# A change to a kernel

A Trainium2 kernel in raw Bass. Each change is traced through the code before it is run; then its result is given, and at the end why.

## The inputs

From the reference program:

~~~python
kernel_name = 'mk_recurrent_d1_jaxref_r8_4da4af'
~~~

The reference program's inputs, by name, type and shape:

~~~text
L0_attn_x: float32 [8, 512, 128]
L0_attn_Wkqv: float32 [4, 128, 384]
L0_attn_Wm1: float32 [4, 128, 256]
L0_attn_bm1: float32 [4, 256]
L0_attn_Wm2: float32 [4, 128, 128]
L0_attn_bm2: float32 [4, 128]
L0_attn_gn_g: float32 [4, 128]
L0_attn_gn_b: float32 [4, 128]
L0_attn_Wf1: float32 [4, 128, 256]
L0_attn_bf1: float32 [4, 256]
L0_attn_Wf2: float32 [4, 256, 128]
L0_attn_bf2: float32 [4, 128]
L0_attn_ln_g: float32 [4, 128]
L0_attn_ln_b: float32 [4, 128]
L0_ffn_gate_w: float32 [128, 8]
L0_ffn_w1: float32 [8, 128, 512]
L0_ffn_b1: float32 [8, 512]
L0_ffn_w2: float32 [8, 512, 128]
L0_ffn_b2: float32 [8, 128]
~~~

## The kernel

This version passes the check below. Parts that the changes do not touch are left out, as marked.

~~~python
import concourse.bass as bass
from concourse import mybir
from contextlib import ExitStack
def retention_moe_kernel(nc, x, Wkqv, Wm1, bm1, Wm2, bm2, gn_g, gn_b, Wf1, bf1, Wf2, bf2, ln_g, ln_b,
                         gate_w, w1, b1, w2, b2, row_floor, out):
    f32 = mybir.dt.float32
    i32 = mybir.dt.int32
    u32 = mybir.dt.uint32
    ALU = mybir.AluOpType
    ACT = mybir.ActivationFunctionType
    AX = mybir.AxisListType.X
    B, S, D = x.shape
    L = Wkqv.shape[0]
    E, FF = w1.shape[0], w1.shape[2]
    P = 128
    C = S // P
    KF = FF // P
    NT = B * C
    TOK = B * S
    SLOT_TILES = (TOK + E * (P - 1)) // P
    H1 = D + 1
    ROW = D + 2
    EPS = 1e-5
    TILE_LAG = 3
    TURN_TILES = SLOT_TILES // (L - 1)
    TILES = SLOT_TILES + TILE_LAG
    assert D == P and SLOT_TILES % (L - 1) == 0 and KF == C and TURN_TILES == 13
    x_slots = nc.dram_tensor("x_slots", [TILES * P, ROW], f32, kind="Internal").ap()
    y_rows = nc.dram_tensor("y_rows", [TOK + TILES * P, D], f32, kind="Internal").ap()
    ctx = ExitStack()
    with ctx:
        def sb(name, shape, dt=f32):
            return ctx.enter_context(nc.sbuf_tensor(name, shape, dt))
        def sem(name):
            return ctx.enter_context(nc.semaphore(name))
        pair = ctx.enter_context(nc.psum_tensor("pair", [P, 2, 512], f32))
        bank = {k: ctx.enter_context(nc.psum_tensor(f"bank{k}", [P, 512], f32)) for k in range(2, 8)}
# ... lines 38 to 43 left out
        moe_b1 = sb("moe_b1", [P, E, FF])
# ... lines 45 to 52 left out
        NPAR = 9
# ... lines 54 to 58 left out
        f1_l = sb("f1_l", [P, 2 * D])
# ... lines 60 to 65 left out
        before = sb("before", [P, P])
# ... lines 67 to 81 left out
        y_sb = sb("y_sb", [P, S])
        G_sb = sb("G_sb", [P, 2, S])
# ... lines 84 to 103 left out
        NROWS = 10 * L
# ... lines 105 to 112 left out
        TE = NT * E
# ... lines 114 to 141 left out
        xtT = sb("xtT", [P, P])
        h_in = sb("h_in", [P, FF])
# ... lines 144 to 166 left out
        pe_g, pe_a, pe_w2, pe_gn, pe_f1 = sem("pe_g"), sem("pe_a"), sem("pe_w2"), sem("pe_gn"), sem("pe_f1")
# ... lines 168 to 173 left out
        gn_done, y_done, G_done = sem("gn_done"), sem("y_done"), sem("G_done")
# ... lines 175 to 179 left out
        pe_xt, xtT_done, pe_h, hb_done, h_done = sem("pe_xt"), sem("xtT_done"), sem("pe_h"), sem("hb_done"), sem("h_done")
# ... lines 181 to 185 left out
        def need(eng, s, v):
            if not isinstance(v, int) or v > 0:
                eng.wait_ge(s, v)
        def alone(eng, s, v):
            eng.wait_ge(s, v)
            if not isinstance(v, int):
                eng.sem_inc(passed, 1)
        def steps(eng, step, turns, width, lag):
            for t in range(width):
                step(0, t)
            with eng.Fori(1, turns) as l:
                for t in range(width):
                    step(l, t)
            for t in range(lag):
                step(turns, t)
        def at(l, t, late, width, count):
            b, l = (t - late) % width, l + (t - late) // width
            if isinstance(l, int) and (l < 0 or l * width + b >= count):
                return None
            return l * width + b, b, l
        LB = L * B
        LAG = 3
        EARLY, LATE, LATER, LAST = range(4)
        TURNS = [[LATE] if t in (0, 3, 5) else [EARLY, LATE] for t in range(B)]
        assert sum(map(len, TURNS)) == TURN_TILES
        def turn(l, t, place):
            if isinstance(l, int) and (l == 0 or l >= L):
                if l == 0 and t == B - 1 and place != EARLY:
                    j = place - LATE
                    return j, TURN_TILES - TILE_LAG + j
                return None
            if place not in TURNS[t]:
                return None
            k = sum(map(len, TURNS[:t])) + TURNS[t].index(place)
            return (l - 1) * TURN_TILES + TILE_LAG + k, k
        def turns_before(l, t, place):
            if isinstance(l, int) and l == 0:
                return max(0, place - LATE) if t == B - 1 else 0
            if isinstance(l, int) and l >= L:
                return TILES
            k = sum(map(len, TURNS[:t])) + sum(p < place for p in TURNS[t])
            return (l - 1) * TURN_TILES + TILE_LAG + k
        def expert(eng, loaded, j, k, behind):
            if behind == TILE_LAG and k >= 2:
                return loaded[k - 2]
            e = eng.value_load(tile_e[0:1, bass.ds(j - behind, 1)], min_val=0, max_val=E - 1)
            if behind == 1:
                loaded[k] = e
            return e
        def first_turns(j):
            return isinstance(j, int) and j < TILE_LAG
        def buffer_of(k):
            return k % 4 if k < 12 else 4
        def used_before(l, k):
            return (l - 1) * (3 if k < 12 else 1) + (k // 4 if k < 12 else 0)
        @block.sync
        def _(sp):
            def load_x(b):
                sp.dma_start(x_sb[:, b * C:(b + 1) * C, :],
                             x[b].rearrange("(c p) d -> p c d", p=P)).then_inc(x_in[b], 16)
# ... lines 246 to 273 left out
            sp.wait_ge(filled_out, 32)
            sp.dma_start(moe_b1[:, :, :], b1.partition_broadcast(P)).then_inc(bias1_in, 16)
            sp.wait_ge(scattered, 16 * NT)
            def load_tile(j, k):
                if not isinstance(j, int):
                    alone(sp, pe_xt, j - TILE_LAG + 1)
                q = buffer_of(k)
                sp.dma_start(xt[q][:, :], x_slots[bass.ds(j * P, P), :]).then_inc(xt_in[q], 16)
            for j in range(TILE_LAG):
                load_tile(j, TURN_TILES - TILE_LAG + j)
# ... lines 284 to 289 left out
            for q in range(5):
                sp.wait_ge(yt_out[q], 16 * (1 + used_before(L, q if q < 4 else 12)))
            sp.wait_ge(pe_h, TILES - 1)
            for b in range(B):
# ... lines 294 to 301 left out
        def _(pool):
# ... lines 303 to 319 left out
            pool.iota(iota_e[:, :], pattern=[[1, E]], base=-E, channel_multiplier=0,
                      allow_small_or_imprecise_dtypes=True).then_inc(ids_made, 1)
            pool.iota(tile_at[:, :], pattern=[[1, TILES]], base=0, channel_multiplier=0,
                      allow_small_or_imprecise_dtypes=True).then_inc(ids_made, 1)
            pool.iota(filled[:, :], pattern=[[P, NT]], base=0, channel_multiplier=0,
                      allow_small_or_imprecise_dtypes=True).then_inc(ids_made, 1)
            def ln_pow(k, b):
                pool.wait_ge(ln_var, k + 1)
                pool.tensor_tensor(ln_rs[:, b % 2, :], ln_ve[:, b % 2, :], half_neg[:, :], ALU.pow)\
                    .then_inc(ln_rstd, 1)
# ... lines 330 to 332 left out
            def set_m(l):
                need(pool, pe_q, (l + 1) * B)
                pool.tensor_copy(m_l[:, :], next_m[:, l, :]).then_inc(m_set, 1)
            def set_w(l):
                need(pool, pe_a, l * B)
                need(pool, th_done, l * B)
                need(pool, gg_done, l * B)
                need(pool, act_done, l * B)
                pool.tensor_copy(par[:, GATE_B:VAL_B + 1], all_par[:, l, GATE_B:VAL_B + 1])
                pool.tensor_copy(w_l[:, :], all_w[:, l, :]).then_inc(w_set, 1)
            def set_w2(l):
                need(pool, pe_w2, l * B)
                need(pool, gn_affine, l * B)
                pool.tensor_copy(w2_l[:, :], all_w2[:, l, :])
                pool.tensor_copy(par[:, W2_B:GN_B + 1], all_par[:, l, W2_B:GN_B + 1]).then_inc(w2_set, 1)
            def set_f1(l):
                need(pool, G_done, l * B * 2)
                pool.tensor_copy(par[:, F_B:F_B + 2], all_par[:, l, F_B:F_B + 2])
                pool.tensor_copy(f1_l[:, :], all_f1[:, l, :]).then_inc(f1_set, 1)
            def set_f2(l):
                need(pool, pe_z, l * B)
                pool.tensor_copy(f2_l[:, :, :], all_f2[:, l, :, :]).then_inc(f2_set, 1)
            def set_ln(l):
                need(pool, hT_done, l * B)
                need(pool, htok_done, l * B)
                pool.tensor_copy(par[:, LN_G:LN_B + 1], all_par[:, l, LN_G:LN_B + 1])
                pool.tensor_copy(lg_l[:, :], all_lg[:, l, :])
                pool.tensor_copy(lb_l[:, :], all_lb[:, l, :]).then_inc(ln_set, 1)
# ... lines 361 to 365 left out
            pool.wait_ge(ln_in, 32)
            def scatter(first, last):
                for k in range(first, last):
                    pool.indirect_dma_start(x_slots[:, :], bass.IndirectOffsetOnAxis(ap=pos[:, k:k + 1], axis=0),
                                            xn[:, k, :], None).then_inc(scattered, 16)
            def step(l, t):
                first = isinstance(l, int) and l == 0
                ends = isinstance(l, int) and l == L
                if not ends and t in (1, 2):
                    (set_w2 if t == 1 else set_f2)(l)
                if w := at(l, t, 3, B, LB):
                    n, b, _ = w
                    if b == 0:
                        pool.wait_ge(ln_set, w[2] + 1)
                    pool.wait_ge(z_done, n + 1)
                    pool.tensor_tensor(hg[:, :, :], zhat[:, b % 2, :, :],
                                       lg_l[:, :].unsqueeze(1).broadcast_to([P, C, D]), ALU.mult)\
                        .then_inc(hg_done, 1)
                    pool.wait_ge(hg_done, n + 1)
                    pool.tensor_tensor(htok[:, b * C:(b + 1) * C, 0:D], hg[:, :, :],
                                       lb_l[:, :].unsqueeze(1).broadcast_to([P, C, D]), ALU.add)\
                        .then_inc(htok_done, 1)
                tile_rows(l, t, EARLY)
                if first and t >= 2:
                    if t == 2:
                        pool.wait_ge(route_done, 1)
                        pool.wait_ge(filled_out, 32)
                    scatter(NT * (t - 2) // (B - 2), NT * (t - 1) // (B - 2))
                if not ends and t in (0, 1, 2, B - 1):
                    {0: set_w, 1: set_f1, 2: set_ln, B - 1: set_m}[t](l)
                tile_rows(l, t, LATE)
                if w := at(l, t, 1, B, LB):
                    pool.wait_ge(gn_var, w[0] + 1)
                    pool.tensor_tensor(gn_rs[:, :], gn_ve[:, :], half_neg[:, 0:1], ALU.pow).then_inc(gn_rstd, 1)
                if w := at(l, t, 2, B, LB):
                    ln_pow(w[0] + B, w[1])
                if w := at(l, t, 1, B, LB):
                    n, b, _ = w
                    pool.wait_ge(gn_done, n + 1)
                    pool.tensor_tensor(y_sb[:, :], gn_sb[:, :], hT[:, b, :], ALU.add).then_inc(y_done, 1)
            def tile_rows(l, t, place):
                w = turn(l, t, place)
                if w is None or first_turns(w[0]):
                    return
                j, k = w
                q = buffer_of(k)
                pool.wait_ge(yt_out[q], 16 * (1 + used_before(l, k)))
                pool.tensor_copy(tile_ids[q][:, :], slot_ids[:, bass.ds(j - TILE_LAG, 1)]).then_inc(ids_set, 1)
                alone(pool, ids_set, j - TILE_LAG + 1)
                alone(pool, yt_done, j - TILE_LAG + 1)
                pool.indirect_dma_start(y_rows[:, :], bass.IndirectOffsetOnAxis(ap=tile_ids[q][:, :], axis=0),
                                        yt[q][:, :], None).then_inc(yt_out[q], 16)
            pool.tensor_copy(m_l[:, :], next_m[:, L - 1, :]).then_inc(m_set, 1)
            for t in range(B):
# ... lines 420 to 424 left out
            for q in range(5):
                pool.indirect_dma_start(y_rows[:, :], bass.IndirectOffsetOnAxis(ap=tile_ids[q][:, :], axis=0),
                                        yt[q][:, :], None).then_inc(yt_out[q], 16)
            pool.wait_ge(ids_in, 16)
            with pool.Fori(1, L) as l:
# ... lines 430 to 439 left out
            for b in range(B):
                pool.wait_ge(e_s, b + 1)
                pool.tensor_tensor(x_sb[:, b * C:(b + 1) * C, :], x_sb[:, b * C:(b + 1) * C, :],
                                   u_sb[:, :, :] if b % 2 else A_sb[:, :, :], ALU.add).then_inc(e_o, 1)
        @block.scalar
        def _(act):
# ... lines 446 to 449 left out
            def ln_apply(k, b, dst, src, done):
                act.wait_ge(ln_shift, k + 1)
                for c in range(C):
                    last = act.activation(dst(c), src(c), ACT.Identity, bias=ln_nb[:, b % 2, c:c + 1],
                                          scale=ln_rs[:, b % 2, c:c + 1])
                last.then_inc(done, 1)
            for b in range(B + 1):
                if b < L:
                    act.wait_ge(pe_wT, b + 1)
                    need(act, pe_prod, b - 1)
                    act.activation(wT_sb[b % 2], bank[2 + b % 2][:, 0:3 * D], ACT.Copy).then_inc(wT_done, 1)
                if b < B:
                    ln_apply(b, b, lambda c: xn[:, b * C + c, 0:D], lambda c: x_sb[:, b * C + c, :], xn_done)
                if b:
                    act.wait_ge(pe_xT, b)
                    act.activation(hT[:, b - 1, :], pair[:, (b - 1) % 2, :], ACT.Copy).then_inc(xT_done, 1)
            def tile_in(l, t, place):
                w = turn(l, t, place)
                if w is not None and not (isinstance(w[0], int) and w[0] < 2):
                    act.wait_ge(pe_hT, w[0] - 1)
                    act.activation(h_T[:, :], bank[4][:, :], ACT.Copy).then_inc(hT_copied, 1)
            def tile_gelu(l, t, place):
                w = turn(l, t, place)
                if w is not None and not (isinstance(w[0], int) and w[0] < 1):
                    act.wait_ge(hb_done, w[0])
                    act.activation(h_act[:, :], h_in[:, :], ACT.Gelu).then_inc(h_done, 1)
            def step(l, t):
                if w := at(l, t, 0, B, LB):
                    act.wait_ge(pe_q, w[0] + 1)
                    act.activation(q_sb[:, :], pair[:, 0, :], ACT.Copy).then_inc(q_done, 1)
                    if isinstance(l, int) and l == 0 and t == 0:
                        act.wait_ge(r_shift, 1)
                        act.activation(r_a[:, :, :], r_c[:, :, :], ACT.Exp).then_inc(r_exp, 1)
                if w := at(l, t, 3, B, LB):
                    n, b, _ = w
                    need(act, hg_done, n - 1)
                    ln_apply(n + B, b, lambda c: zhat[:, b % 2, c, :], lambda c: bank[7][:, c * D:(c + 1) * D], z_done)
                if w := at(l, t, 1, B, LB):
                    act.wait_ge(pe_g, w[0] + 1)
                    act.activation(th_sb[:, :], bank[3][:, :], ACT.Tanh, bias=par[:, GATE_B:GATE_B + 1],
                                   scale=0.5).then_inc(th_done, 1)
                    act.activation(gg_sb[:, :], bank[3][:, :], ACT.Identity, bias=par[:, GATE_B:GATE_B + 1],
                                   scale=0.5).then_inc(gg_done, 1)
                tile_in(l, t, EARLY)
                if w := at(l, t, 3, B, LB):
                    n, b, _ = w
                    act.wait_ge(pe_zT, n + 1)
                    if b == 0:
                        act.wait_ge(ln_set, w[2] + 1)
                    act.activation(hT[:, b, :], pair[:, 1, :], ACT.Identity, bias=par[:, LN_B:LN_B + 1],
                                   scale=par[:, LN_G:LN_G + 1]).then_inc(hT_done, 1)
                tile_gelu(l, t, EARLY)
                if w := at(l, t, 2, B, LB):
                    for k in range(2):
                        act.wait_ge(pe_f1, w[0] * 2 + k + 1)
                        act.activation(G_sb[:, k, :], bank[4 - k][:, :], ACT.Gelu,
                                       bias=par[:, F_B + k:F_B + k + 1]).then_inc(G_done, 1)
                for place in (LATE, LATER, LAST):
                    tile_in(l, t, place)
                    if place == LATE and (w := at(l, t, 0, B, LB)):
                        act.wait_ge(pe_uT, w[0] + 1)
                        act.activation(uT_sb[:, :], bank[2][:, :], ACT.Copy).then_inc(uT_done, 1)
                    if place == LATE and (w := at(l, t, 1, B, LB)):
                        act.wait_ge(gn_affine, w[0] + 1)
                        act.activation(gn_sb[:, :], bank[6][:, :], ACT.Identity, bias=gn_bi[:, :],
                                       scale=gn_sc[:, :]).then_inc(gn_done, 1)
                    tile_gelu(l, t, place)
            steps(act, step, L, B, LAG)
            for b in range(B):
                act.wait_ge(y_in[b], 16)
                need(act, e_s, b - 1)
                if b == 0:
                    act.wait_ge(e_half, 1)
                for c in range(C):
                    k = b * C + c
                    last = act.activation((th_sb if b % 2 else gg_sb)[:, c * D:(c + 1) * D],
                                          y_tok[:, b, c * D:(c + 1) * D], ACT.Tanh, scale=half_w[:, k:k + 1])
                last.then_inc(e_th, 1)
        @block.vector
        def _(dve):
            loaded = {}
            def ln_stats(k, b, src):
                for c in range(C):
                    last = dve.bn_stats(ln_st[:, b % 2, c, :], src(c))
                last.then_inc(ln_chain, 1)
                alone(dve, ln_chain, 2 * k + 1)
                for c in range(C):
                    last = dve.bn_aggr(ln_mv[:, b % 2, c, :], ln_st[:, b % 2, c, :])
                last.then_inc(ln_chain, 1)
                dve.wait_ge(ln_chain, 2 * k + 2)
                dve.tensor_scalar(ln_ve[:, b % 2, :], ln_mv[:, b % 2, :, 1], EPS, None, ALU.add)\
                    .then_inc(ln_var, 1)
            def ln_shifts(k, b):
                dve.wait_ge(ln_rstd, k + 1)
                dve.scalar_tensor_tensor(ln_nb[:, b % 2, :], ln_mv[:, b % 2, :, 0], -1.0, ln_rs[:, b % 2, :],
                                         ALU.mult, ALU.mult).then_inc(ln_shift, 1)
            bm1T = rowsT[:, R_BM1:R_BM1 + 2 * L].rearrange("p (l k) -> p l k", k=2)
            bf1T = rowsT[:, R_BF1:R_BF1 + 2 * L].rearrange("p (l k) -> p l k", k=2)
            def products(l):
                dve.wait_ge(pe_prod, l + 1)
                src = bank[4 + l % 2]
                dve.tensor_copy(next_m[:, (l - 1) % L, :], src[:, 0:D])
                dve.tensor_copy(all_w[:, l, :], src[:, D:3 * D])
                dve.tensor_tensor(all_par[:, l, F_B:F_B + 2], bf1T[:, l, :], src[:, 3 * D:3 * D + 2],
                                  ALU.subtract).then_inc(prod_done, 1)
            for b in range(B + 1):
# ... lines 556 to 561 left out
                if b == 1:
                    dve.wait_ge(pe_rows, 1)
                    dve.tensor_copy(rowsT[:, :], bank[6][:, 0:NROWS]).then_inc(rows_done, 1)
                    dve.wait_ge(rows_done, 1)
                    dve.tensor_scalar(all_par[:, :, GATE_B], bm1T[:, :, 1], 0.5, None, ALU.mult)
                    dve.tensor_copy(all_par[:, :, VAL_B], bm1T[:, :, 0])
                    dve.tensor_copy(all_par[:, :, W2_B], rowsT[:, R_BM2:R_BM2 + L])
                    dve.tensor_copy(all_par[:, :, GN_G], rowsT[:, R_GG:R_GG + L])
                    dve.tensor_tensor(all_par[:, :, GN_B], rowsT[:, R_GB:R_GB + L], rowsT[:, R_BF2:R_BF2 + L],
                                      ALU.add)
                    dve.tensor_copy(all_par[:, :, LN_G], rowsT[:, R_LG:R_LG + L])
                    dve.tensor_copy(all_par[:, :, LN_B], rowsT[:, R_LB:R_LB + L]).then_inc(par_done, 1)
# ... lines 574 to 576 left out
            def chain(inst):
                inst.then_inc(r_step, 1)
                done[0] += 1
                dve.wait_ge(r_step, done[0])
            def over_e(v):
                return v.unsqueeze(2).broadcast_to([P, NT, E])
            def over_t(v):
                return v.unsqueeze(1).broadcast_to([P, NT, E])
            def choose():
                dve.wait_ge(ids_made, 4)
# ... lines 587 to 595 left out
                dve.wait_ge(r_exp, 1)
                chain(dve.tensor_reduce(r_sum[:, :], r_a[:, :, :], AX, ALU.add))
                chain(dve.reciprocal(weight[:, :], r_sum[:, :]))
                dve.tensor_scalar(half_w[:, :], weight[:, :], 0.5, None, ALU.mult).then_inc(e_half, 1)
            def place():
                dve.wait_ge(pe_prefix, 1)
                prefix = bank[5][:, 0:TE].rearrange("p (t e) -> p t e", e=E)
                total = bank[5][:, TE:2 * TE].rearrange("p (t e) -> p t e", e=E)
                chain(dve.tensor_copy(r_tot[:, :, :], total.rearrange("p t e -> p e t")))
                chain(dve.tensor_tensor_scan(r_cum[:, :, :].rearrange("p e t -> p (e t)"), ones[:, 0:TE],
                                             r_tot[:, :, :].rearrange("p e t -> p (e t)"), 0.0, ALU.mult, ALU.add))
                chain(dve.memset(r_prev[:, :], 0.0))
                chain(dve.tensor_copy(r_prev[:, 1:E], r_cum[:, 0:E - 1, NT - 1]))
                chain(dve.tensor_tensor(r_n[:, :], r_cum[:, :, NT - 1], r_prev[:, :], ALU.subtract))
                chain(dve.tensor_tensor(r_k[:, :, :], r_n[:, :].unsqueeze(2).broadcast_to([P, E, NT]),
                                        filled[:, :].unsqueeze(1).broadcast_to([P, E, NT]), ALU.is_gt))
                chain(dve.tensor_reduce(r_nt[:, :], r_k[:, :, :], AX, ALU.add))
                chain(dve.tensor_tensor_scan(r_end[:, :], ones[:, 0:E], r_nt[:, :], 0.0, ALU.mult, ALU.add))
                chain(dve.tensor_tensor(r_base[:, :], r_end[:, :], r_nt[:, :], ALU.subtract))
                chain(dve.scalar_tensor_tensor(r_base[:, :], r_base[:, :], float(P), r_prev[:, :], ALU.mult, ALU.subtract))
                chain(dve.tensor_tensor(r_lg[:, :, :], r_cum[:, :, :].rearrange("p e t -> p t e"), total, ALU.subtract))
                chain(dve.tensor_tensor(r_lg[:, :, :], r_lg[:, :, :], prefix, ALU.add))
                chain(dve.tensor_tensor(r_lg[:, :, :], r_lg[:, :, :], over_t(r_base[:, :]), ALU.add))
                chain(dve.tensor_tensor(r_lg[:, :, :], r_lg[:, :, :], r_oh[:, :, :], ALU.mult))
                chain(dve.tensor_reduce(posf[:, :], r_lg[:, :, :], AX, ALU.add))
                chain(dve.tensor_copy(pos[:, :], posf[:, :]))
                chain(dve.tensor_tensor(r_te[:, :, :], tile_at[:, :].unsqueeze(2).broadcast_to([P, TILES, E]),
                                        r_end[:, :].unsqueeze(1).broadcast_to([P, TILES, E]), ALU.is_ge))
                chain(dve.tensor_reduce(tile_ef[:, :], r_te[:, :, :], AX, ALU.add))
                dve.tensor_scalar(tile_e[:, :], tile_ef[:, :], float(E - 1), None, ALU.min).then_inc(route_done, 1)
            u_pair = pair[:, :, 0:2 * H1].rearrange("p k (c w) -> p k c w", c=2)
            def step(l, t):
                if w := at(l, t, 0, B, LB):
                    n, b, _ = w
                    dve.wait_ge(pe_S, n + 1)
                    dve.tensor_copy(S_sb[:, 0, :], pair[:, 1, 0:H1]).then_inc(S_part, 1)
                    for c in range(1, C - 1):
                        dve.wait_ge(S_part, n * (C - 2) + c)
                        dve.tensor_tensor(S_sb[:, c, :], pair[:, 1, c * H1:(c + 1) * H1], S_sb[:, c - 1, :], ALU.add)\
                            .then_inc(S_part if c < C - 2 else S_done, 1)
                tile_out(l, t, EARLY)
                if w := at(l, t, 0, B, LB):
                    n, b, _ = w
                    dve.wait_ge(pe_A, n + 1)
                    dve.tensor_tensor(A_sb[:, :, :], pair[:, 0, :].rearrange("p (c i) -> p c i", c=C),
                                      causal[:, :].unsqueeze(1).broadcast_to([P, C, P]), ALU.mult)\
                        .then_inc(A_done, 1)
                if w := at(l, t, 1, B, LB):
                    n, b, _ = w
                    dve.wait_ge(gg_done, n + 1)
                    dve.wait_ge(th_done, n + 1)
                    dve.scalar_tensor_tensor(gate_t[:, :], th_sb[:, :], 1.0, gg_sb[:, :], ALU.add, ALU.mult)\
                        .then_inc(gt_done, 1)
                    dve.wait_ge(gt_done, n + 1)
                    dve.wait_ge(pe_a, n + 1)
                    dve.scalar_tensor_tensor(act_sb[:, :], bank[2][:, :], par[:, VAL_B:VAL_B + 1], gate_t[:, :],
                                             ALU.add, ALU.mult).then_inc(act_done, 1)
                tile_hidden(l, t, EARLY)
                if w := at(l, t, 0, B, LB):
                    n, b, _ = w
# ... lines 656 to 668 left out
                if w := at(l, t, 1, B, LB):
                    n, b, _ = w
                    dve.wait_ge(pe_w2, n + 1)
                    if b == 0:
                        dve.wait_ge(w2_set, w[2] + 1)
                    dve.bn_stats(gs_st[:, :], bank[6][:, :]).then_inc(gs_chain, 1)
                    alone(dve, gs_chain, n * 3 + 1)
                    dve.bn_aggr(gs_mv[:, :], gs_st[:, :]).then_inc(gs_chain, 1)
                    dve.wait_ge(gs_chain, n * 3 + 2)
                    dve.tensor_tensor(gs[:, 0:1], gs_mv[:, 0:1], par[:, W2_B:W2_B + 1], ALU.add).then_inc(gs_chain, 1)
                    dve.wait_ge(gs_chain, n * 3 + 3)
                    dve.scalar_tensor_tensor(gs[:, 1:2], gs[:, 0:1], gs[:, 0:1], gs_mv[:, 1:2], ALU.mult, ALU.add)\
                        .then_inc(gs_done, 1)
                for place_ in (LATE, LATER, LAST):
                    tile_out(l, t, place_)
                    if place_ == LATE and (w := at(l, t, 1, B, LB)):
                        n, b, _ = w
                        dve.wait_ge(pe_gn, n + 1)
                        dve.tensor_copy(gn_m[:, :], bank[3][:, 0:2]).then_inc(gn_chain, 1)
                        dve.wait_ge(gn_chain, n * 4 + 1)
                        dve.scalar_tensor_tensor(gn_nv[:, :], gn_m[:, 0:1], gn_m[:, 0:1], gn_m[:, 1:2],
                                                 ALU.mult, ALU.subtract).then_inc(gn_chain, 1)
                        dve.wait_ge(gn_chain, n * 4 + 2)
                        dve.tensor_scalar(gn_ve[:, :], gn_nv[:, :], -1.0, EPS, ALU.mult, ALU.add).then_inc(gn_var, 1)
                    if place_ == LATE and (w := at(l, t, 2, B, LB)):
                        dve.wait_ge(pe_z, w[0] + 1)
                        ln_stats(w[0] + B, w[1], lambda c: bank[7][:, c * D:(c + 1) * D])
                    if place_ == LATE and (w := at(l, t, 1, B, LB)):
                        n, b, _ = w
                        dve.wait_ge(gn_rstd, n + 1)
# ... lines 699 to 702 left out
                        dve.scalar_tensor_tensor(gn_bi[:, :], gn_d[:, :], gn_sc[:, :], par[:, GN_B:GN_B + 1],
                                                 ALU.mult, ALU.add).then_inc(gn_affine, 1)
                    tile_hidden(l, t, place_)
                    if place_ == LATE and (w := at(l, t, 2, B, LB)):
                        ln_shifts(w[0] + B, w[1])
                if isinstance(l, int) and l == 0 and t < 2:
                    (choose, place)[t]()
            def tile_out(l, t, place_):
                w = turn(l, t, place_)
                if w is None or first_turns(w[0]):
                    return
                j, k = w
                q = buffer_of(k)
                e = expert(dve, loaded, j, k, TILE_LAG)
                bias = moe_b2[:, bass.ds(e, 1), :].rearrange("p a f -> p (a f)")
                dve.wait_ge(yt_out[q], 16 * (1 + used_before(l, k)))
                dve.wait_ge(pe_y, j - TILE_LAG + 1)
                dve.tensor_tensor(yt[q][:, :], bank[5][:, 0:D], bias, ALU.add).then_inc(yt_done, 1)
            def tile_hidden(l, t, place_):
                w = turn(l, t, place_)
                if w is None:
                    return
                j, k = w
                if not (isinstance(j, int) and j < 1):
                    e = expert(dve, loaded, j, k, 1)
                    bias = moe_b1[:, bass.ds(e, 1), :].rearrange("p a f -> p (a f)")
                    if isinstance(j, int) and j == 1:
                        dve.wait_ge(experts_in, 48)
                        dve.wait_ge(bias1_in, 16)
                    need(dve, h_done, j - 1)
                    dve.wait_ge(pe_h, j)
                    dve.tensor_tensor(h_in[:, :], bank[5][:, :], bias, ALU.add).then_inc(hb_done, 1)
                dve.wait_ge(pe_xt, j + 1)
                dve.tensor_copy(xtT[:, :], bank[4][:, 0:P]).then_inc(xtT_done, 1)
            steps(dve, step, L, B, LAG)
            for b in range(B):
                dve.wait_ge(e_th, b + 1)
                f = (th_sb if b % 2 else gg_sb)
                dve.scalar_tensor_tensor(f[:, :], f[:, :], 1.0, y_tok[:, b, :], ALU.add, ALU.mult).then_inc(e_t, 1)
                dve.wait_ge(e_t, b + 1)
                dve.wait_ge(e_sw, b + 1)
                need(dve, e_o, b - 1)
                dve.tensor_tensor((u_sb if b % 2 else A_sb)[:, :, :], f[:, :].rearrange("p (c d) -> p c d", c=C),
                                  sw[:, b * C:(b + 1) * C, 0:D], ALU.mult).then_inc(e_s, 1)
        @block.tensor
        def _(pe):
            mm = nc.tensor.matmul
            loaded = {}
            pe.wait_ge(const_made, 6)
            pe.wait_ge(rows_in, 16 * 8)
            pe.transpose(bank[6][:, 0:NROWS], rows[:, :], ident[0:NROWS, 0:NROWS]).then_inc(pe_rows, 1)
            def weights_T(l):
                need(pe, wT_done, l - 1)
                for j, part in enumerate((1, 0, 2)):
                    last = pe.transpose(bank[2 + l % 2][:, j * D:(j + 1) * D],
                                        wkqv_sb[:, l, part * D:(part + 1) * D], ident[:, :])
                last.then_inc(pe_wT, 1)
            def products(l):
                pe.wait_ge(wT_done, l + 1)
                need(pe, prod_done, l - 1)
                dst, src = bank[4 + l % 2], wT_sb[l % 2]
                mm(dst[:, 0:D], src[:, 0:D], src[:, D:2 * D], start=True, stop=True)
                mm(dst[:, D:3 * D], src[:, 2 * D:3 * D], wm1_sb[:, l, :], start=True, stop=True)
                for k in range(2):
                    last = mm(dst[:, 3 * D + k:3 * D + k + 1], all_f1[:, l, k * D:(k + 1) * D],
                              rowsT[:, R_BF2 + l:R_BF2 + l + 1], start=True, stop=True)
                last.then_inc(pe_prod, 1)
            for b in range(B + 1):
# ... lines 771 to 786 left out
                if b:
# ... lines 788 to 790 left out
                    for c in range(C):
                        k = (b - 1) * C + c
                        last = mm(bank[7][:, k * E:(k + 1) * E], hT[:, b - 1, c * P:(c + 1) * P], gate_sb[:, :],
                                  start=True, stop=True)
                    last.then_inc(pe_gate, 1)
            pe.wait_ge(col_made, 2)
            pe.wait_ge(prod_done, L)
            def tile_back(l, t, place, gelu_read):
                w = turn(l, t, place)
                if w is None:
                    return
                j, k = w
                if not first_turns(j):
                    e = expert(pe, loaded, j, k, TILE_LAG)
                    of_e = [moe_w2[:, bass.ds(e, 1), i, :].rearrange("p a d -> p (a d)") for i in range(KF)]
                    pe.wait_ge(hT_copied, j - 2)
                    pe.wait_ge(hb_done, j - 1)
                    for i in range(KF):
                        last = mm(bank[5][:, 0:D], h_T[:, i * P:(i + 1) * P], of_e[i],
                                  start=i == 0, stop=i == KF - 1)
                    last.then_inc(pe_y, 1)
                if not (isinstance(j, int) and j < 2):
                    pe.wait_ge(h_done, j - 1)
                    pe.wait_ge(xtT_done, j)
                    pe.wait_ge(G_done, gelu_read)
                    for i in range(KF):
                        last = pe.transpose(bank[4][:, i * P:(i + 1) * P], h_act[:, i * P:(i + 1) * P], ident[:, :])
                    last.then_inc(pe_hT, 1)
            def tile_front(l, t, place, gelu_read):
                w = turn(l, t, place)
                if w is None:
                    return
                j, k = w
                if not (isinstance(j, int) and j < 1):
                    e = expert(pe, loaded, j, k, 1)
                    of_e = moe_w1[:, bass.ds(e, 1), :].rearrange("p a f -> p (a f)")
                    if isinstance(j, int) and j == 1:
                        pe.wait_ge(experts_in, 48)
                    pe.wait_ge(xtT_done, j)
                    if isinstance(j, int):
                        need(pe, hb_done, j - 1)
                    need(pe, yt_done, j - 2)
                    mm(bank[5][:, :], xtT[:, :], of_e,
                       start=True, stop=True).then_inc(pe_h, 1)
                q = buffer_of(k)
                before_l = used_before(l, k) + (1 if q >= 2 else 0) if not isinstance(l, int) else 0
                pe.wait_ge(xt_in[q], 16 * (before_l + 1))
                need(pe, hT_copied, j - 1)
                pe.wait_ge(G_done, gelu_read)
                pe.transpose(bank[4][:, 0:P], xt[q][:, 0:D], ident[:, :]).then_inc(pe_xt, 1)
            def step(l, t):
                first = isinstance(l, int) and l == 0
                if w := at(l, t, 0, B, LB):
                    n, b, _ = w
                    tok = (lambda c: xn[:, b * C + c, 0:H1]) if first else (lambda c: htok[:, b * C + c, :])
                    if not first:
                        pe.wait_ge(htok_done, n - B + 1)
                        pe.wait_ge(hT_done, n - B + 1)
                    need(pe, u_done, n)
                    for c in range(C - 1):
                        last = mm(pair[:, 1, c * H1:(c + 1) * H1], tok(c)[:, 0:D], tok(c), start=True, stop=True)
                    last.then_inc(pe_S, 1)
                    if b == 0:
                        pe.wait_ge(m_set, w[2] + 1)
                    mm(pair[:, 0, :], m_l[:, :], hT[:, b, :], start=True, stop=True).then_inc(pe_q, 1)
                if w := at(l, t, 1, B, LB):
                    n, b, _ = w
                    pe.wait_ge(uT_done, n + 1)
                    if b == 0:
                        pe.wait_ge(w_set, w[2] + 1)
                    need(pe, gn_chain, 4 * n - 3)
                    mm(bank[3][:, :], w_l[:, D:2 * D], uT_sb[:, :], start=True, stop=True).then_inc(pe_g, 1)
                    mm(bank[2][:, :], w_l[:, 0:D], uT_sb[:, :], start=True, stop=True).then_inc(pe_a, 1)
                n2 = l * B + t - 2
                tile_back(l, t, EARLY, n2 * 2 - 1)
                if w := at(l, t, 0, B, LB):
                    n, b, _ = w
                    pe.wait_ge(q_done, n + 1)
                    for c in range(C):
                        at_c = slice(c * P, (c + 1) * P)
                        last = mm(pair[:, 0, at_c], hT[:, b, at_c], q_sb[:, at_c], start=True, stop=True)
                    last.then_inc(pe_A, 1)
                tile_front(l, t, EARLY, n2 * 2 - 1)
                if w := at(l, t, 3, B, LB):
                    n, b, _ = w
                    pe.wait_ge(z_done, n + 1)
                    need(pe, S_done, n + LAG + 1 if not (isinstance(n, int) and n + LAG >= LB) else LB)
                    need(pe, u_done, n + LAG if not (isinstance(n, int) and n + LAG >= LB) else LB)
                    for c in range(C):
                        last = pe.transpose(pair[:, 1, c * P:(c + 1) * P], zhat[:, b % 2, c, :], ident[:, :])
                    last.then_inc(pe_zT, 1)
                if w := at(l, t, 2, B, LB):
                    n, b, _ = w
                    pe.wait_ge(y_done, n + 1)
                    if b == 0:
                        pe.wait_ge(f1_set, w[2] + 1)
                    need(pe, xtT_done, turns_before(l, t, LATE))
                    need(pe, G_done, 2 * n - 1)
                    need(pe, gg_done, n + 2 if not (isinstance(n, int) and n + 2 > LB) else LB)
                    for k in range(2):
                        mm(bank[4 - k][:, :], f1_l[:, k * D:(k + 1) * D], y_sb[:, :], start=True, stop=True)\
                            .then_inc(pe_f1, 1)
                if w := at(l, t, 0, B, LB):
                    n, b, _ = w
                    tok = (lambda c: xn[:, b * C + c, 0:H1]) if first else (lambda c: htok[:, b * C + c, :])
                    pe.wait_ge(A_done, n + 1)
                    pe.wait_ge(S_done, n + 1)
                    need(pe, hT_done, n - LAG + 1)
                    for c in range(C):
                        dst = pair[:, c // 2, (c % 2) * H1:(c % 2 + 1) * H1]
                        last = mm(dst, A_sb[:, c, :], tok(c), start=True, stop=c == 0)
                        if c:
                            last = mm(dst, q_sb[:, c * P:(c + 1) * P], S_sb[:, c - 1, :], start=False, stop=True)
                    last.then_inc(pe_u, 1)
                if w := at(l, t, 1, B, LB):
                    n, b, _ = w
                    pe.wait_ge(act_done, n + 1)
                    if b == 0:
                        pe.wait_ge(w2_set, w[2] + 1)
                    need(pe, gn_done, n)
                    mm(bank[6][:, :], w2_l[:, :], act_sb[:, :], start=True, stop=True).then_inc(pe_w2, 1)
                tile_back(l, t, LATE, n2 * 2 + 1)
                if w := at(l, t, 2, B, LB):
                    n, b, _ = w
                    need(pe, z_done, n)
                    pe.wait_ge(G_done, 2 * n + 2)
                    if b == 0:
                        pe.wait_ge(f2_set, w[2] + 1)
                    for c in range(C):
                        at_c = slice(c * P, (c + 1) * P)
                        mm(bank[7][:, at_c], y_sb[:, at_c], ident[:, :], start=True, stop=False, is_transpose=True)
                        for k in range(2):
                            last = mm(bank[7][:, at_c], G_sb[:, k, at_c], f2_l[:, k, :], start=False, stop=k == 1)
                    last.then_inc(pe_z, 1)
                if w := at(l, t, 1, B, LB):
                    n, b, _ = w
                    pe.wait_ge(gs_done, n + 1)
                    need(pe, G_done, 2 * n)
                    pe.wait_ge(gg_done, n + 1)
                    mm(bank[3][:, 0:2], mean_of[:, :], gs[:, :], start=True, stop=True).then_inc(pe_gn, 1)
                tile_front(l, t, LATE, n2 * 2 + 1)
                if w := at(l, t, 0, B, LB):
                    n, b, _ = w
                    pe.wait_ge(u_done, n + 1)
                    need(pe, act_done, n)
                    for c in range(C):
                        last = pe.transpose(bank[2][:, c * P:(c + 1) * P], u_sb[:, c, :], ident[:, :])
                    last.then_inc(pe_uT, 1)
                for place in (LATER, LAST):
                    tile_back(l, t, place, n2 * 2 + 1)
                    tile_front(l, t, place, n2 * 2 + 1)
                if isinstance(l, int) and l == 0 and t == 0:
                    pe.wait_ge(r_shift, 2)
                    oh = r_oh[:, :, :].rearrange("p t e -> p (t e)")
                    mm(bank[5][:, 0:TE], before[:, :], oh, start=True, stop=True)
                    mm(bank[5][:, TE:2 * TE], ones[:, 0:P], oh, start=True, stop=True).then_inc(pe_prefix, 1)
                if isinstance(l, int) and l == 0 and t == B - 2:
                    pe.wait_ge(route_done, 1)
            steps(pe, step, L, B, LAG)
_INS = ['L0_attn_x', 'L0_attn_Wkqv', 'L0_attn_Wm1', 'L0_attn_bm1', 'L0_attn_Wm2', 'L0_attn_bm2', 'L0_attn_gn_g',
        'L0_attn_gn_b', 'L0_attn_Wf1', 'L0_attn_bf1', 'L0_attn_Wf2', 'L0_attn_bf2', 'L0_attn_ln_g', 'L0_attn_ln_b',
        'L0_ffn_gate_w', 'L0_ffn_w1', 'L0_ffn_b1', 'L0_ffn_w2', 'L0_ffn_b2']
def kernel(**inputs):
# ... lines 954 to 959 left out
    for name in _INS:
        a = np.ascontiguousarray(inputs[name])
        arrays[f"in_{name}"] = a
        args.append(nc.dram_tensor(f"in_{name}", a.shape, mb.dt.from_np(a.dtype), kind="ExternalInput").ap())
    B, S, D = inputs['L0_attn_x'].shape
    i = np.arange(S, dtype=np.float32).reshape(S // 128, 128).T
    arrays["row_floor"] = np.ascontiguousarray(np.sqrt(np.float32(D)) * (1 + np.sqrt(i))).astype(np.float32)
    args.append(nc.dram_tensor("row_floor", arrays["row_floor"].shape, mb.dt.float32, kind="ExternalInput").ap())
    out = nc.dram_tensor("out", (B, S, D), mb.dt.float32, kind="ExternalOutput").ap()
    retention_moe_kernel(nc, *args, out)
    r = run_bass_kernel_spmd(nc, [arrays], core_ids=[0])
    return r.results[0]["out"]
~~~

## The check

Each version is built for the chip and then run in the instruction-level simulator with its race detector on. The run must end, and the outputs must be finite and agree with the reference within bounds. A version can fail by a data race, a semaphore race, a deadlock, NaN or inf, wrong values, a read of memory that it has not written, or a refusal by the build. The simulator fills memory that was never written with NaN and refuses most reads of bytes that still belong to an earlier tile. The race detector takes semaphore waits and drains, with what follows from them, as order. Queue order serves between TensorE's matmuls and transposes, except in the row-tile case below; on another engine it does not order a compute instruction's write after an earlier compute instruction's read, whatever the distance. It also counts as data races, when nothing orders them, two engines on one PSUM bank and 32-partition quadrant, reads included; two matmuls from different row tiles of one tiling mode into one bank and quadrant; and two Pool instructions in which different Q7 cores both read or both write the same 16 partitions, the cores being counted from each operand's start partition. A wait on an engine's compute instruction covers its earlier compute instructions. Most reads of SBUF or PSUM bytes last written under another tensor's name are refused, padding included.

## Change 1, to the kernel above

~~~diff
--- before.py
+++ after.py
@@ -468,18 +468,23 @@
                 if w is not None and not (isinstance(w[0], int) and w[0] < 2):
                     act.wait_ge(pe_hT, w[0] - 1)
                     act.activation(h_T[:, :], bank[4][:, :], ACT.Copy).then_inc(hT_copied, 1)
-            def tile_gelu(l, t, place):
-                w = turn(l, t, place)
+            def tile_gelu(w):
                 if w is not None and not (isinstance(w[0], int) and w[0] < 1):
                     act.wait_ge(hb_done, w[0])
                     act.activation(h_act[:, :], h_in[:, :], ACT.Gelu).then_inc(h_done, 1)
+            def last_turn(l, t):
+                if isinstance(l, int) and (l == 0 or t > 0):
+                    return None
+                return turn(l, t - 1, LATE) if t else ((l - 1) * TURN_TILES + TILE_LAG - 1, TURN_TILES - 1)
             def step(l, t):
+                first = isinstance(l, int) and l == 0
                 if w := at(l, t, 0, B, LB):
                     act.wait_ge(pe_q, w[0] + 1)
                     act.activation(q_sb[:, :], pair[:, 0, :], ACT.Copy).then_inc(q_done, 1)
                     if isinstance(l, int) and l == 0 and t == 0:
                         act.wait_ge(r_shift, 1)
                         act.activation(r_a[:, :, :], r_c[:, :, :], ACT.Exp).then_inc(r_exp, 1)
+                tile_gelu(last_turn(l, t))
                 if w := at(l, t, 3, B, LB):
                     n, b, _ = w
                     need(act, hg_done, n - 1)
@@ -498,11 +503,11 @@
                         act.wait_ge(ln_set, w[2] + 1)
                     act.activation(hT[:, b, :], pair[:, 1, :], ACT.Identity, bias=par[:, LN_B:LN_B + 1],
                                    scale=par[:, LN_G:LN_G + 1]).then_inc(hT_done, 1)
-                tile_gelu(l, t, EARLY)
+                tile_gelu(turn(l, t, EARLY))
                 if w := at(l, t, 2, B, LB):
                     for k in range(2):
                         act.wait_ge(pe_f1, w[0] * 2 + k + 1)
-                        act.activation(G_sb[:, k, :], bank[4 - k][:, :], ACT.Gelu,
+                        act.activation(G_sb[:, k, :], bank[3 + k][:, :], ACT.Gelu,
                                        bias=par[:, F_B + k:F_B + k + 1]).then_inc(G_done, 1)
                 for place in (LATE, LATER, LAST):
                     tile_in(l, t, place)
@@ -513,7 +518,8 @@
                         act.wait_ge(gn_affine, w[0] + 1)
                         act.activation(gn_sb[:, :], bank[6][:, :], ACT.Identity, bias=gn_bi[:, :],
                                        scale=gn_sc[:, :]).then_inc(gn_done, 1)
-                    tile_gelu(l, t, place)
+                    if first and place < LAST:
+                        tile_gelu(turn(l, t, place))
             steps(act, step, L, B, LAG)
             for b in range(B):
                 act.wait_ge(y_in[b], 16)
@@ -634,6 +640,7 @@
                         dve.tensor_tensor(S_sb[:, c, :], pair[:, 1, c * H1:(c + 1) * H1], S_sb[:, c - 1, :], ALU.add)\
                             .then_inc(S_part if c < C - 2 else S_done, 1)
                 tile_out(l, t, EARLY)
+                tile_expert(l, t, EARLY)
                 if w := at(l, t, 0, B, LB):
                     n, b, _ = w
                     dve.wait_ge(pe_A, n + 1)
@@ -681,6 +688,7 @@
                         .then_inc(gs_done, 1)
                 for place_ in (LATE, LATER, LAST):
                     tile_out(l, t, place_)
+                    tile_expert(l, t, place_)
                     if place_ == LATE and (w := at(l, t, 1, B, LB)):
                         n, b, _ = w
                         dve.wait_ge(pe_gn, n + 1)
@@ -718,22 +726,25 @@
                 dve.wait_ge(yt_out[q], 16 * (1 + used_before(l, k)))
                 dve.wait_ge(pe_y, j - TILE_LAG + 1)
                 dve.tensor_tensor(yt[q][:, :], bank[5][:, 0:D], bias, ALU.add).then_inc(yt_done, 1)
+            def tile_expert(l, t, place_):
+                w = turn(l, t, place_)
+                if w is not None and not (isinstance(w[0], int) and w[0] < 1):
+                    expert(dve, loaded, w[0], w[1], 1)
             def tile_hidden(l, t, place_):
                 w = turn(l, t, place_)
                 if w is None:
                     return
                 j, k = w
+                dve.wait_ge(pe_xt, j + 1)
+                dve.tensor_copy(xtT[:, :], bank[4][:, 0:P]).then_inc(xtT_done, 1)
                 if not (isinstance(j, int) and j < 1):
-                    e = expert(dve, loaded, j, k, 1)
-                    bias = moe_b1[:, bass.ds(e, 1), :].rearrange("p a f -> p (a f)")
                     if isinstance(j, int) and j == 1:
                         dve.wait_ge(experts_in, 48)
                         dve.wait_ge(bias1_in, 16)
                     need(dve, h_done, j - 1)
                     dve.wait_ge(pe_h, j)
-                    dve.tensor_tensor(h_in[:, :], bank[5][:, :], bias, ALU.add).then_inc(hb_done, 1)
-                dve.wait_ge(pe_xt, j + 1)
-                dve.tensor_copy(xtT[:, :], bank[4][:, 0:P]).then_inc(xtT_done, 1)
+                    dve.tensor_tensor(h_in[:, :], bank[5][:, :], moe_b1[:, bass.ds(loaded[k], 1), :]
+                                      .rearrange("p a f -> p (a f)"), ALU.add).then_inc(hb_done, 1)
             steps(dve, step, L, B, LAG)
             for b in range(B):
                 dve.wait_ge(e_th, b + 1)
@@ -862,7 +873,7 @@
                     mm(bank[3][:, :], w_l[:, D:2 * D], uT_sb[:, :], start=True, stop=True).then_inc(pe_g, 1)
                     mm(bank[2][:, :], w_l[:, 0:D], uT_sb[:, :], start=True, stop=True).then_inc(pe_a, 1)
                 n2 = l * B + t - 2
-                tile_back(l, t, EARLY, n2 * 2 - 1)
+                tile_back(l, t, EARLY, n2 * 2)
                 if w := at(l, t, 0, B, LB):
                     n, b, _ = w
                     pe.wait_ge(q_done, n + 1)
@@ -870,7 +881,7 @@
                         at_c = slice(c * P, (c + 1) * P)
                         last = mm(pair[:, 0, at_c], hT[:, b, at_c], q_sb[:, at_c], start=True, stop=True)
                     last.then_inc(pe_A, 1)
-                tile_front(l, t, EARLY, n2 * 2 - 1)
+                tile_front(l, t, EARLY, n2 * 2)
                 if w := at(l, t, 3, B, LB):
                     n, b, _ = w
                     pe.wait_ge(z_done, n + 1)
@@ -884,11 +895,12 @@
                     pe.wait_ge(y_done, n + 1)
                     if b == 0:
                         pe.wait_ge(f1_set, w[2] + 1)
-                    need(pe, xtT_done, turns_before(l, t, LATE))
-                    need(pe, G_done, 2 * n - 1)
                     need(pe, gg_done, n + 2 if not (isinstance(n, int) and n + 2 > LB) else LB)
+                    need(pe, G_done, 2 * n)
                     for k in range(2):
-                        mm(bank[4 - k][:, :], f1_l[:, k * D:(k + 1) * D], y_sb[:, :], start=True, stop=True)\
+                        if k == 1:
+                            need(pe, xtT_done, turns_before(l, t, LATE))
+                        mm(bank[3 + k][:, :], f1_l[:, k * D:(k + 1) * D], y_sb[:, :], start=True, stop=True)\
                             .then_inc(pe_f1, 1)
                 if w := at(l, t, 0, B, LB):
                     n, b, _ = w
@@ -909,7 +921,7 @@
                         pe.wait_ge(w2_set, w[2] + 1)
                     need(pe, gn_done, n)
                     mm(bank[6][:, :], w2_l[:, :], act_sb[:, :], start=True, stop=True).then_inc(pe_w2, 1)
-                tile_back(l, t, LATE, n2 * 2 + 1)
+                tile_back(l, t, LATE, n2 * 2 + 2)
                 if w := at(l, t, 2, B, LB):
                     n, b, _ = w
                     need(pe, z_done, n)
@@ -928,7 +940,7 @@
                     need(pe, G_done, 2 * n)
                     pe.wait_ge(gg_done, n + 1)
                     mm(bank[3][:, 0:2], mean_of[:, :], gs[:, :], start=True, stop=True).then_inc(pe_gn, 1)
-                tile_front(l, t, LATE, n2 * 2 + 1)
+                tile_front(l, t, LATE, n2 * 2 + 2)
                 if w := at(l, t, 0, B, LB):
                     n, b, _ = w
                     pe.wait_ge(u_done, n + 1)
@@ -937,8 +949,8 @@
                         last = pe.transpose(bank[2][:, c * P:(c + 1) * P], u_sb[:, c, :], ident[:, :])
                     last.then_inc(pe_uT, 1)
                 for place in (LATER, LAST):
-                    tile_back(l, t, place, n2 * 2 + 1)
-                    tile_front(l, t, place, n2 * 2 + 1)
+                    tile_back(l, t, place, n2 * 2 + 2)
+                    tile_front(l, t, place, n2 * 2 + 2)
                 if isinstance(l, int) and l == 0 and t == 0:
                     pe.wait_ge(r_shift, 2)
                     oh = r_oh[:, :, :].rearrange("p t e -> p (t e)")
~~~

### Trace

1. Hunks, in order.
   - ACT: `tile_gelu` takes a turn pair. `last_turn` is new, and the Gelu of a LATE turn moves to the next step, after the `q_sb` copy (`h_act`, `h_in`, `hb_done`, `h_done`).
   - ACT: the f1 Gelu reads `bank[3 + k]`, not `bank[4 - k]`.
   - ACT: inside the place loop, Gelu remains only for l == 0 and place < LAST.
   - DVE: `tile_expert` does the `value_load` after `tile_out`. `tile_hidden` copies `xtT` (bank 4) before the `h_in` add (bank 5) and uses `loaded[k]`.
   - PE: the `G_done` thresholds of `tile_back`/`tile_front` go from 2·n2−1 to 2·n2 (EARLY), and from 2·n2+1 to 2·n2+2 (the others).
   - PE: f1 writes bank 3, then bank 4. The `xtT_done` wait sits before k == 1, and `G_done` is 2n.

2. Sizes. Bank width gives FF = 512, KF = C = 4, S = 512. The 13 turns give 2B−3 = 13, so B = 8, NT = 32. With E = 8, SLOT_TILES = 39, which fits L = 4, TILES = 42, LB = 32. Turns: (0,7) carries j = 0, 1, 2. Loop k by t is 0 / 1,2 / 3,4 / 5 / 6,7 / 8 / 9,10 / 11,12.

3. Is every Gelu issued once, in order? At (0,7), LATE j=0 is skipped, LATER j=1 runs, LAST j=2 is left out. At (1,0), `((l - 1) * TURN_TILES + TILE_LAG - 1, ...)` gives j=2. At (1,1), `turn(l, 0, LATE)` gives j=3, then EARLY j=4; at (1,2) LATE j=5 follows. At (3,7), EARLY is j=40. At (4,0), `last_turn` gives 3·13+2 = 41, and t=1,2 return None. That is 1..41, each once, so `h_done` counts agree with j.

4. `h_act` overwrite: Gelu j writes while PE's transposes at turn j read Gelu j−1. `tile_in(j)` waits `pe_hT >= j-1` and stands earlier on ACT, for the deferred Gelu too. For j=1 there is no earlier reader. `h_in` is rewritten only after `need(dve, h_done, j - 1)`. Ordered.

5. Does deferral close a cycle? The deferred Gelu now follows `pe_q` of the new step.
   - PE issues S and q before `tile_back(EARLY)`, whose `h_done >= j-1` needs this Gelu. S needs `u_done n` and `htok_done`/`hT_done n-7`, all from earlier steps.
   - `pe_g` needs `uT_done` from the previous ACT step, which precedes the deferred Gelu.
   - The Gelu needs `hb_done j'`, which DVE posts in the old step's `tile_hidden(LATE)`. That needs `h_done j'-1`: the EARLY Gelu of that step, or at t = 0, 3, 5 the deferred Gelu at its head.
   - At (0,7) LAST, DVE needs `h_done >= 1`, supplied by LATER. PE's front of j=2 needs `hT_copied >= 1`, supplied by `tile_in(2)`, which is still before (1,0).
   - At (4,0) `hb_done >= 41` needs `h_done >= 40`, the EARLY Gelu at (3,7).
   No cycle appears.

6. `tile_hidden` order. The `xtT` copy waits `pe_xt >= j+1`. That transpose is issued after the `mm(bank[5], xtT, ...)` of the same turn, and the Trainium skill's PSUM page states that MATMULs start and complete in program order, so the old `xtT` has been read. `xtT_done` no longer implies `hb_done`. Who leaned on that? `tile_front` in the loop overwrites bank 5 with no `hb_done` wait of its own, but `tile_back(j)` just before it on PE waits `hb_done >= j-1`. For integer j, `need(pe, hb_done, j - 1)` is explicit. `tile_out` in between is covered by `need(pe, yt_done, j - 2)`. The suspicion fails.

7. Expert index. `tile_expert` sets `loaded[k]` before `tile_hidden` of the same place, for EARLY and for the place loop alike. `tile_out` at k≥2 reads `loaded[k-2]`, loaded with tile j−3, before k is set; k<2 loads afresh. At k=2 in (1,1), `loaded[0]` comes from (1,0) LATE of the same iteration. Is `tile_e` ready for the first load, j=1? It is placed at (0,7) LATER, after `tile_hidden` for j=0 waited `pe_xt >= 1`. That rests on `xt_in`, on SP's `scattered`, and on Pool's `route_done`. The write of `tile_e` is ordered before the load.

8. Bank 4. The k=1 Gelu brings `G_done` to 2n+2. EARLY at step n2 must outlast Gelu n2−1: 2(n2−1)+2 = 2·n2, the new number. LATE must outlast n2: 2·n2+2. First: (0,7) has n2=5 and needs 12, which ACT reaches before its `tile_in` calls. Middle: (1,1) EARLY, n2=7, needs 14, posted at (1,0). In the opposite direction, f1 k=1 waits `xtT_done >= turns_before`: at (1,1) that is 5, covering turns 0..4; at (4,0) it is 42, posted by turn 41. The hidden transposes in bank 4 were copied out before the xt transpose, by `need(pe, hT_copied, j - 1)`. All three engines are separated on the bank.

9. Bank 3. f1 k=0 now goes to it. Its neighbours are `pe_g` of n+1, read by th and gg and closed by `gg_done >= n+2` (capped at 32 for n=31), and DVE's `gn_m` read. At (4,1) no `pe_g` runs, so does `gn_m` of n=31 stay ordered? `y_done >= 32` rests on `gn_done`, `gn_affine` and the gn chain of 31, so it does. The next writer, `pe_gn`, waits `G_done >= 2(n2+1)`, which includes the k=0 Gelu. The following `pe_g` comes after that and after `gn_chain`. The previous f1 readers are covered by `G_done >= 2n`, which z in the previous step already awaited.

10. Pairing. `f1_l` slice k, bias `F_B + k` and `G_sb[:, k]` still share k, and both sides use `bank[3 + k]`. `G_sb` overwrite: `pe_f1` of n is issued after z of n−1 on PE, so the wait on it covers that read. Values are unchanged.

11. Legality. No new tensor and no new operand kind appears. ACT and DVE read PSUM, PE writes it. The dynamic slice on `moe_b1` stays as it was; only its load is earlier, and up to k = 10 `loaded[k]` had to live until k+2 anyway. The `bn_aggr` and indirect DMA waits are untouched.

12. Omitted parts of choose, step and kernel carry no changed line. The riskiest new accesses are f1 k=0 into bank 3 without the `xtT_done` wait, closed by `need(pe, gg_done, n + 2 ...)` with `y_done`, and the bank 4 reuse, closed by the raised `G_done` thresholds. No fault was found, so the forecast is a pass.

Verdict before the run: it passes the check (chance of passing: 91 in 100).

### Result

The version passed the check.

## Why change 1 passed

A near version failed with a data race:

~~~text
PsumBankConflict: PSUM bank conflict (core 0): PE WRITE(bank4) and the earlier Activation READ(bank4) both use PSUM bank 4, partitions 0-31, and nothing orders them: the earlier instruction is Activation instruction #140 and engine PE is only synchronized with Activation instructions through #139.
Prior Instruction I-1235 : ACT Activation wait:S[pe_f1]>=R[Activation_tmp_1232] out=[dt.float32@G_sb_set+512:[[1024, 128], [1, 512]]] in=[dt.float32@bank4_set:[[512, 128], [1, 512]], dt.float32@par_set+6:[[9, 128], [1, 1]], 1, 0] func=ActivationFunctionType.Gelu  update:S[G_done]++1
[cut]
~~~

From that version to this one:

~~~diff
--- before.py
+++ after.py
@@ -874,5 +874,5 @@
                     mm(bank[2][:, :], w_l[:, 0:D], uT_sb[:, :], start=True, stop=True).then_inc(pe_a, 1)
                 n2 = l * B + t - 2
-                tile_back(l, t, EARLY, n2 * 2 - 1)
+                tile_back(l, t, EARLY, n2 * 2)
                 if w := at(l, t, 0, B, LB):
                     n, b, _ = w
@@ -882,5 +882,5 @@
                         last = mm(pair[:, 0, at_c], hT[:, b, at_c], q_sb[:, at_c], start=True, stop=True)
                     last.then_inc(pe_A, 1)
-                tile_front(l, t, EARLY, n2 * 2 - 1)
+                tile_front(l, t, EARLY, n2 * 2)
                 if w := at(l, t, 3, B, LB):
                     n, b, _ = w
@@ -922,5 +922,5 @@
                     need(pe, gn_done, n)
                     mm(bank[6][:, :], w2_l[:, :], act_sb[:, :], start=True, stop=True).then_inc(pe_w2, 1)
-                tile_back(l, t, LATE, n2 * 2 + 1)
+                tile_back(l, t, LATE, n2 * 2 + 2)
                 if w := at(l, t, 2, B, LB):
                     n, b, _ = w
@@ -941,5 +941,5 @@
                     pe.wait_ge(gg_done, n + 1)
                     mm(bank[3][:, 0:2], mean_of[:, :], gs[:, :], start=True, stop=True).then_inc(pe_gn, 1)
-                tile_front(l, t, LATE, n2 * 2 + 1)
+                tile_front(l, t, LATE, n2 * 2 + 2)
                 if w := at(l, t, 0, B, LB):
                     n, b, _ = w
@@ -950,6 +950,6 @@
                     last.then_inc(pe_uT, 1)
                 for place in (LATER, LAST):
-                    tile_back(l, t, place, n2 * 2 + 1)
-                    tile_front(l, t, place, n2 * 2 + 1)
+                    tile_back(l, t, place, n2 * 2 + 2)
+                    tile_front(l, t, place, n2 * 2 + 2)
                 if isinstance(l, int) and l == 0 and t == 0:
                     pe.wait_ge(r_shift, 2)
~~~

The fragile point is bank 4. The change swaps the two f1 products, so bank 4 is now read by the second Gelu of a batch, the increment that takes `G_done` to 2n+2; before the swap it was the first, 2n+1. `tile_back(l, t, LATE, n2 * 2 + 2)` makes PE wait for both before its `h_act` transposes into `bank[4]`.

The near version kept `n2 * 2 + 1`. Its message names the Gelu writing `G_sb_set+512`, which is k = 1, and says PE is synchronized only through #139, likely the k = 0 Gelu. It does not name the PE line. Likely it is `tile_back` LATE at (1, 0): n2 = 6, j = 3, a wait for 13 where 14 is needed. At (0, 7) LATE has j = 0 and writes nothing there.

The other raised thresholds repeat a wait PE already holds: z's `pe.wait_ge(G_done, 2 * n + 2)` stands before the LATE front, the LATER and LAST calls, and the next step's EARLY calls.

The rule is the check's and the Trainium skill's PSUM page's: two engines on one bank and quadrant must be ordered, by semaphore. In the old kernel k = 0 used bank 4, so 2n+1 sufficed.

On a chip. No chip run of this version is shown, and a pass in the simulator leaves that open.

The trace in hindsight. The forecast was right. Step 8 decided it: it set 2·n2+2 against the increment of the k = 1 Gelu and found bank 4 ordered both ways. Step 8 did not see that z's `G_done` wait already covers EARLY and the LATE front, so that only the LATE `tile_back` depended on its new number. Step 5 leans on `u_done`, whose increment is in left-out lines. The pass settles, for the simulator only, the deadlock question of step 5, the reordered `xtT` copy of step 6 and the bank 3 reuse of step 9.

To carry over. When a change swaps which PSUM bank each of two counted steps uses, recompute every wait that guards reuse of either bank from the count its new last reader posts, and note which waits earlier on the same engine already cover it.
